# A change to a kernel

A Trainium2 kernel in raw Bass for eight cores. Each change is traced through the code before it is run; then its result is given, and at the end why.

## The inputs

From the reference program:

~~~python
kernel_name = 'mk_seq_preln_d1_jaxref_2048_1afed4'
def setup_inputs(seed: int = 0):
    np.random.seed(seed)
    _w = jnp.asarray
    def _L0_attn_setup():
        import jax, jax.numpy as jnp
        import numpy as np
        HEADS = 16
        key = jax.random.key(seed)
        ks = jax.random.split(key, 5)
        B, T, D = (2, 2048, 2048)
        s = 0.02
        return {'x': jax.random.normal(ks[0], (B, T, D), dtype=jnp.float32), 'Wq': jax.random.normal(ks[1], (D, D), dtype=jnp.float32) * s, 'Wk': jax.random.normal(ks[2], (D, D), dtype=jnp.float32) * s, 'Wv': jax.random.normal(ks[3], (D, D), dtype=jnp.float32) * s, 'Wo': jax.random.normal(ks[4], (D, D), dtype=jnp.float32) * s}
    _L0_attn_in = _L0_attn_setup()
    def _L0_ffn_setup():
        import jax, jax.numpy as jnp
        import numpy as np
        NORM_EPS = 1e-05
        def _quant_input(x):
            s = 127.0 / jnp.clip(jnp.max(jnp.abs(x), axis=-1, keepdims=True), 1e-05, None)
            return jnp.clip(jnp.round(x * s), -128.0, 127.0) / s
        def _rmsnorm(x, w, eps):
            return x * jax.lax.rsqrt(jnp.mean(x * x, axis=-1, keepdims=True) + eps) * w
        key = jax.random.key(seed)
        k0, k1, k2 = jax.random.split(key, 3)
        dim, hidden = (2048, 5632)
        x = jax.random.normal(k0, (4, 2048, dim), dtype=jnp.float32)
        w13 = jax.random.normal(k1, (2 * hidden, dim), dtype=jnp.float32) * 0.02
        w2 = jax.random.normal(k2, (dim, hidden), dtype=jnp.float32) * 0.02
        norm_w = jnp.ones((hidden,), dtype=jnp.float32)
        return {'x': x, 'w13': w13, 'w2': w2, 'norm_w': norm_w}
    _L0_ffn_in = _L0_ffn_setup()
    _d = {
        "L0_attn_x": _L0_attn_in["x"],
        "L0_attn_Wq": _L0_attn_in["Wq"],
        "L0_attn_Wk": _L0_attn_in["Wk"],
        "L0_attn_Wv": _L0_attn_in["Wv"],
        "L0_attn_Wo": _L0_attn_in["Wo"],
        "L0_ffn_w13": _L0_ffn_in["w13"],
        "L0_ffn_w2": _L0_ffn_in["w2"],
        "L0_ffn_norm_w": _L0_ffn_in["norm_w"],
    }
    _x0 = _d["L0_attn_x"]
    _d["L0_attn_x"] = jax.random.normal(jax.random.fold_in(jax.random.key(seed), 1), (4, 2048, 2048), dtype=_x0.dtype)
    del _x0
    return _d
~~~

## The kernel

This version passes the check below. Parts that the changes do not touch are left out, as marked.

~~~python
import contextlib
import numpy as np
import concourse.bass as bass
import concourse.mybir as mybir
from concourse.alu_op_type import AluOpType
from concourse.bass_utils import run_bass_kernel_spmd
F32 = mybir.dt.float32
BF16 = mybir.dt.bfloat16
AF = mybir.ActivationFunctionType
AX = mybir.AxisListType
ADD = AluOpType.add
SUB = AluOpType.subtract
MUL = AluOpType.mult
MAXOP = AluOpType.max
EPS = 1e-5
MAGIC = 12582912.0
RSCALE = 1.0 / 32.0
T, D, H, F = 2048, 2048, 16, 5632
TQ = T // 2
NB = T // 128
NQB = TQ // 128
DC = D // 128
FB = F // 128
NP = FB // 11
ISC = 1.0 / float(np.sqrt(T))
KIB = 1024
BASE = 16512
STEPS = []
for _i in range(NQB):
    if _i < 4:
        STEPS.append((_i, _i * 128, 512))
    STEPS.append((_i, max(512, _i * 128), TQ))
NS = len(STEPS)
FIRST = [k for k in range(NS) if STEPS[k][1] == STEPS[k][0] * 128]
PRE = []
for _b in range(NB):
    PRE.append([("V", 0, _b)])
    if _b % 4 == 3:
        PRE[_b].append(("K", 0, _b // 4))
        if _b // 4 < 2:
            PRE[_b].append(("Q", 0, _b // 4))
PRE[NB - 1].append(("S", 0, 0))
MAIN = []
for _h in range(H):
    m = []
    if _h < H - 1:
        m += [("K", _h + 1, 0), ("K", _h + 1, 2), ("Q", _h + 1, 0),
              ("Q", _h + 1, 1), ("K", _h + 1, 1), ("K", _h + 1, 3)]
        g = _h // 4
        if g < 3 and _h % 4 < 3:
            lo, hi = ((0, 6), (6, 11), (11, 16))[_h % 4]
            m += [("V", g + 1, b) for b in range(lo, hi)]
            if _h % 4 == 2:
                m.append(("S", g + 1, 0))
    else:
        m += [("O", 0, 0), ("O", 1, 0)]
    MAIN.append(m)
UNITS = {"V": 16, "K": 16, "Q": 16, "S": 14, "O": 15}
TILES = [x for seg in PRE for x in seg] + [x for m in MAIN for x in m]
INDEX = {x: n for n, x in enumerate(TILES)}
def last_index(kind, a):
    return max(n for x, n in INDEX.items() if x[0] == kind and x[1] == a)
def fill_counts(h):
    total = sum(UNITS[x[0]] for x in MAIN[h])
    return [(k + 1) * total // NS - k * total // NS for k in range(NS)]
def tiles_done(h, k):
    upto = sum(fill_counts(h)[:k + 1])
    before = upto - fill_counts(h)[k]
    out, at = [], 0
    for x in MAIN[h]:
        at += UNITS[x[0]]
        if before < at <= upto:
            out.append(x)
    return out
FT = [(0, 0), (1, 0), (0, 1), (1, 1)]
# ... lines 76 to 78 left out
NT = len(FT)
LAST_OF_HALF = [max(t for t in range(NT) if FT[t][1] == hf) for hf in range(2)]
LAST_OF_FB = [max(t for t in range(NT) if FT[t][0] == fb) for fb in range(FB)]
def build_program():
    nc = bass.Bass("TRN2", target_bir_lowering=False)
    xt_d = nc.dram_tensor("xt", [T, D], F32, kind="ExternalInput").ap()
    wqk_d = nc.dram_tensor("wqk", [H, 128, 2 * D], F32, kind="ExternalInput").ap()
    wv_d = nc.dram_tensor("wv", [4, 128, DC * 512], F32, kind="ExternalInput").ap()
    wo_d = nc.dram_tensor("wo", [4, 128, DC * 512], F32, kind="ExternalInput").ap()
    w13_d = nc.dram_tensor("w13", [FB, 128, 2 * D], F32, kind="ExternalInput").ap()
    w2_d = nc.dram_tensor("w2", [4, 128, FB * 512], F32, kind="ExternalInput").ap()
    nw_d = nc.dram_tensor("nw", [128, FB], F32, kind="ExternalInput").ap()
    id_d = nc.dram_tensor("ident", [128, 128], F32, kind="ExternalInput").ap()
    mask_d = nc.dram_tensor("masks", [128, 256], F32, kind="ExternalInput").ap()
    out_d = nc.dram_tensor("out", [TQ, D], F32, kind="ExternalOutput").ap()
    x1sp_d = nc.dram_tensor("x1sp", [TQ, D], F32, kind="ExternalOutput").ap()
    def place(name, offset, cols, dtype):
        return nc.alloc_sbuf_tensor_at(name, [128, cols], dtype, offset=BASE + offset)
    identb = place("identb", 0, 128, BF16)
    identf = place("identf", 256, 128, F32)
    masks = place("masks_sb", 768, 256, F32)
    onesb = place("onesb", 1792, 128, BF16)
    onesf = place("onesf", 2048, 128, F32)
    ind = place("ind", 2560, 64, BF16)
    cnt = place("cnt", 2688, 8, F32)
    epsc = place("epsc", 2720, 1, F32)
    nw = place("nw_sb", 2752, FB, F32)
    nw2 = place("nw2", 3904, FB, F32)
    bst = [place(f"bst{i}", 2944 + 96 * i, 24, F32) for i in range(2)]
    vsuf = [place(f"vsuf{i}", 3136 + 128 * i, 32, F32) for i in range(2)]
    cols = place("cols", 3392, 128, F32)
# ... lines 110 to 130 left out
    wv = place("wv_sb", 116 * KIB, DC * 512, BF16)
# ... lines 132 to 137 left out
    eb = [place(f"eb{i}", (188 + 2 * i) * KIB, 1024, BF16) for i in range(3)]
    xin = [place(f"xin{i}", (68 + 8 * i) * KIB, D, F32) for i in range(3)]
    xhat = [place(f"xhat{i}", (92 + 4 * i) * KIB, D, BF16) for i in range(2)]
    wo = [place("wo0", 100 * KIB, DC * 512, BF16), place("wo1", 116 * KIB, DC * 512, BF16),
          place("wo2", 36 * KIB, DC * 512, BF16), place("wo3", 52 * KIB, DC * 512, BF16)]
    xqfm = place("xqfm", 4 * KIB, DC * TQ, BF16)
    x1s = [place(f"x1s{i}", (148 + 8 * i) * KIB, D, F32) for i in range(3)]
    yb = place("yb", 132 * KIB, D, F32)
    xq = [place(f"xq{i}", (140 + 4 * i) * KIB, D, BF16) for i in range(2)]
    xres = [place(f"xres{i}", (202 + 2 * i) * KIB, 512, F32) for i in range(2)]
    arena = place("arena", 36 * KIB, FB * TQ, BF16)
    mxacc = place("mxacc", 124 * KIB, TQ, F32)
    sqacc = place("sqacc", 128 * KIB, TQ, F32)
    slab = [place(f"slab{i}", o * KIB, 2 * D, BF16) for i, o in enumerate((194, 186, 132, 140))]
    rt = [place(f"rt{i}", (172 + 2 * i) * KIB, 512, F32) for i in range(2)]
    ut = [place(f"ut{i}", (176 + 2 * i) * KIB, 512, F32) for i in range(2)]
# ... lines 154 to 163 left out
    PS = es.enter_context(nc.psum_tensor("PS", [128, 4096], F32))
    PSb = PS[:].bitcast(BF16)
    sem = lambda name: es.enter_context(nc.semaphore(name))
    def bank(b, w=512):
        return PS[:, b * 512: b * 512 + w]
    d_const = sem("d_const")
    d_constb = sem("d_constb")
    d_x = [sem(f"d_x{i}") for i in range(3)]
    d_wv = sem("d_wv")
    d_wqk = [sem(f"d_wqk{i}") for i in range(2)]
    d_wo = [sem(f"d_wo{i}") for i in range(4)]
    d_xres = [sem(f"d_xres{i}") for i in range(2)]
    d_sp = [sem(f"d_sp{i}") for i in range(3)]
    d_w13 = [sem(f"d_w13{i}") for i in range(4)]
    d_w2 = [sem(f"d_w2{i}") for i in range(NW2)]
    d_x1r = [sem(f"d_x1r{i}") for i in range(4)]
    d_out = [sem(f"d_out{i}") for i in range(4)]
    g_const = sem("g_const")
    g_acc = sem("g_acc")
    a_sd = sem("a_sd")
    a_xh = sem("a_xh")
    a_pj = sem("a_pj")
    a_exp = sem("a_exp")
    a_sd2 = sem("a_sd2")
    a_y = sem("a_y")
    a_z = sem("a_z")
    a_r = sem("a_r")
    a_sq = sem("a_sq")
    a_sd4 = sem("a_sd4")
    v_stat = sem("v_stat")
    v_rs = sem("v_rs")
    v_ev = sem("v_ev")
    v_mask = sem("v_mask")
    v_pvu = sem("v_pvu")
    v_att = sem("v_att")
    v_wo = sem("v_wo")
    v_st2 = sem("v_st2")
    v_rs2 = sem("v_rs2")
# ... lines 202 to 212 left out
    p_t = sem("p_t")
    p_pj = sem("p_pj")
    p_s = sem("p_s")
    p_pv = sem("p_pv")
    p_wo = sem("p_wo")
# ... lines 218 to 222 left out
    p_w2 = sem("p_w2")
    ST1_AT, BC1_AT = 5, 11
    PASSES = [(e, hf) for e in range(4) for hf in range(2)]
    blk = es.enter_context(nc.Block())
    @blk.sync
    def sync_program(sy):
        sy.dma_start(xin[0][:], xt_d[0:128, :]).then_inc(d_x[0], 16)
        sy.dma_start(identf[:], id_d[:]).then_inc(d_const, 16)
        sy.dma_start(masks[:], mask_d[:]).then_inc(d_const, 16)
        sy.dma_start(nw[:], nw_d[:]).then_inc(d_const, 16)
        for b in range(1, NB):
            if b >= 3:
                sy.wait_ge(a_xh, b - 2)
            sy.dma_start(xin[b % 3][:], xt_d[b * 128:(b + 1) * 128, :]).then_inc(d_x[b % 3], 16)
        for n in range(NQB * 4):
            tc, e = divmod(n, 4)
            if n >= 2:
                sy.wait_ge(v_wo, n - 1)
            sy.dma_start(xres[n % 2][:], xt_d[tc * 128:(tc + 1) * 128, e * 512:(e + 1) * 512]
                         ).then_inc(d_xres[n % 2], 16)
            if e == 1 and tc >= 1:
                sy.wait_ge(v_wo, 4 * tc)
                sy.dma_start(x1sp_d[(tc - 1) * 128:tc * 128, :], x1s[(tc - 1) % 3][:]
                             ).then_inc(d_sp[(tc - 1) % 3], 16)
        sy.wait_ge(v_wo, 4 * NQB)
        sy.dma_start(x1sp_d[(NQB - 1) * 128:NQB * 128, :], x1s[(NQB - 1) % 3][:]
                     ).then_inc(d_sp[(NQB - 1) % 3], 16)
        for i in range(3):
            sy.wait_ge(d_sp[i], 16 * len(range(i, NQB, 3)))
        sy.wait_ge(p_f, 2 * NT)
        idx = 0
        for p, (e, hf) in enumerate(PASSES):
            for j in range(4):
                tc = hf * 4 + j
                if idx >= 4:
                    sy.wait_ge(v_o, idx - 3)
                sy.dma_start(x1r[idx % 4][:], x1sp_d[tc * 128:(tc + 1) * 128, e * 512:(e + 1) * 512]
                             ).then_inc(d_x1r[idx % 4], 16)
                if idx >= 3:
                    o = idx - 3
                    oe, ohf = PASSES[o // 4]
                    otc = ohf * 4 + o % 4
                    sy.wait_ge(v_o, o + 1)
                    sy.dma_start(out_d[otc * 128:(otc + 1) * 128, oe * 512:(oe + 1) * 512],
                                 ot[o % 4][:]).then_inc(d_out[o % 4], 16)
                idx += 1
        for o in range(idx - 3, idx):
            oe, ohf = PASSES[o // 4]
            otc = ohf * 4 + o % 4
            sy.wait_ge(v_o, o + 1)
            sy.dma_start(out_d[otc * 128:(otc + 1) * 128, oe * 512:(oe + 1) * 512],
                         ot[o % 4][:]).then_inc(d_out[o % 4], 16)
        for i in range(4):
            sy.wait_ge(d_out[i], 16 * (idx // 4))
    @blk.gpsimd
    def gpsimd_program(g):
        g.dma_start(identb[:], id_d[:]).then_inc(d_constb, 16)
        g.dma_start(wv[:], wv_d[0]).then_inc(d_wv, 16)
        g.dma_start(wqk[0][:], wqk_d[0]).then_inc(d_wqk[0], 16)
        g.dma_start(wqk[1][:], wqk_d[1]).then_inc(d_wqk[1], 16)
        g.memset(onesb[:], 1.0)
        g.memset(onesf[:], 1.0)
        g.memset(epsc[:], EPS)
        g.memset(ind[:], 0.0)
        g.drain()
        for i in range(1, NQB):
            g.memset(ind[:, i * 8:i * 8 + i], 1.0)
        for j in range(NQB):
            g.memset(cnt[:, j:j + 1], 128.0 * (NB - 2 - 2 * j))
        g.drain()
        g.memset(cols[:, 126:128], 0.0).then_inc(g_const, 1)
        g.wait_ge(p_pj, last_index("V", 0) + 1)
        g.dma_start(wv[:], wv_d[1]).then_inc(d_wv, 16)
        for h in range(2, H):
            g.wait_ge(p_pj, max(last_index("K", h - 2), last_index("Q", h - 2)) + 1)
            g.dma_start(wqk[h % 2][:], wqk_d[h]).then_inc(d_wqk[h % 2], 16)
            if h in (4, 8):
                g.wait_ge(p_pj, last_index("V", h // 4) + 1)
                g.dma_start(wv[:], wv_d[h // 4 + 1]).then_inc(d_wv, 16)
            if h == 12:
                g.wait_ge(p_pj, last_index("V", 3) + 1)
                g.dma_start(wo[1][:], wo_d[1]).then_inc(d_wo[1], 16)
            if h == 13:
                g.wait_ge(p_pv, 12 * NS)
                g.dma_start(wo[0][:], wo_d[0]).then_inc(d_wo[0], 16)
        g.wait_ge(p_pj, max(last_index("K", H - 1), last_index("Q", H - 1)) + 1)
        g.dma_start(wo[2][:], wo_d[2]).then_inc(d_wo[2], 16)
        g.dma_start(wo[3][:], wo_d[3]).then_inc(d_wo[3], 16)
        g.wait_ge(p_pv, H * NS)
        g.dma_start(slab[0][:], w13_d[0]).then_inc(d_w13[0], 16)
        g.wait_ge(v_att, 2 * H)
        g.dma_start(slab[1][:], w13_d[1]).then_inc(d_w13[1], 16)
        g.wait_ge(p_t2, 2 * NQB)
        g.dma_start(slab[2][:], w13_d[2]).then_inc(d_w13[2], 16)
        g.dma_start(slab[3][:], w13_d[3]).then_inc(d_w13[3], 16)
        for t, (fb, hf) in enumerate(FT):
# ... lines 319 to 322 left out
            else:
                g.wait_ge(g_acc, t)
                g.tensor_tensor(acc, acc, sq[t % 2][:], op=ADD).then_inc(g_acc, 1)
            for nxt in range(4, FB):
                if LAST_OF_FB[nxt - 4] == t:
                    g.wait_ge(p_f, 2 * t + 2)
                    g.dma_start(slab[nxt % 4][:], w13_d[nxt]).then_inc(d_w13[nxt % 4], 16)
            if t in (40, 44):
                pc = (t - 40) // 4
                g.wait_ge(v_xq, 2 * NQB)
                for i in range(3):
                    g.wait_ge(d_sp[i], 16 * len(range(i, NQB, 3)))
                g.dma_start(w2s[pc][:], w2_d[0][:, pc * 5632:(pc + 1) * 5632]).then_inc(d_w2[pc], 16)
        for pc in range(2, 4 * NP):
# ... lines 337 to 349 left out
    def tensor_program(t):
        def project(n):
            kind, a, b = TILES[n]
            pb = n % 2
            if n >= 2:
                t.wait_ge(a_pj, n - 1)
            if kind == "V":
                t.wait_ge(d_wv, 16 * (a + 1))
                if a == 0:
                    t.wait_ge(v_ev, 2 * b + 2)
                for c in range(DC):
                    ins = t.matmul(bank(pb), lnx[:, c * T + b * 128:c * T + b * 128 + 128],
                                   wv[:, c * 512:c * 512 + 512], start=(c == 0), stop=(c == DC - 1))
                    if c == DC - 1:
                        ins.then_inc(p_pj, 1)
                    yield
            elif kind in ("K", "Q"):
                t.wait_ge(d_wqk[a % 2], 16 * (a // 2 + 1))
                if a == 0:
                    t.wait_ge(v_ev, 8 * b + 8)
                w0 = D if kind == "K" else 0
                for c in range(DC):
                    ins = t.matmul(bank(pb), wqk[a % 2][:, w0 + c * 128:w0 + c * 128 + 128],
                                   lnx[:, c * T + b * 512:c * T + b * 512 + 512],
                                   start=(c == 0), stop=(c == DC - 1))
                    if c == DC - 1:
                        ins.then_inc(p_pj, 1)
                    yield
            elif kind == "S":
                t.wait_ge(a_pj, n)
                k = 0
                for hh in range(4):
                    for i in range(1, NQB):
                        for blkno in (i, NQB + i):
                            ins = t.matmul(PS[:, pb * 512 + hh * 8:pb * 512 + hh * 8 + 8],
                                           vt[a % 2][:, blkno * 512 + hh * 128:blkno * 512 + hh * 128 + 128],
                                           ind[:, i * 8:i * 8 + 8],
                                           start=(k == 0), stop=(k == 55), skip_group_check=True)
                            k += 1
                            if k == 56:
                                ins.then_inc(p_pj, 1)
                            if k % 4 == 0:
                                yield
            else:
                t.wait_ge(d_wo[a], 16)
                t.wait_ge(v_att, 2 * (H - 2) + 1)
                for c in range(DC - 1):
                    t.matmul(bank(pb), att[:, c * TQ:c * TQ + 128],
                             wo[a][:, c * 512:c * 512 + 512], start=(c == 0), stop=False)
                    yield
        def transposes1(b):
            t.wait_ge(a_xh, b + 1)
            if b >= 2:
                t.wait_ge(v_ev, 2 * b - 2)
            for half in range(2):
                bo = (4 + 2 * (b % 2) + half) * 1024
                for i in range(8):
                    c = half * 8 + i
                    ins = t.transpose(PSb[:, bo + i * 128:bo + i * 128 + 128],
                                      xhat[b % 2][:, c * 128:c * 128 + 128], identb[:])
                ins.then_inc(p_t, 1)
        t.wait_ge(d_constb, 16)
        t.wait_ge(g_const, 1)
        transposes1(0)
        n = 0
        for b in range(NB):
            if b + 1 < NB:
                transposes1(b + 1)
            for _ in PRE[b]:
                for _u in project(n):
                    pass
                n += 1
        def fill_stream(first):
            for m in range(first, len(TILES)):
                yield from project(m)
        stream = fill_stream(n)
        for h in range(H):
            hh, vb = h % 4, vt[(h // 4) % 2]
            for k, (i, lo, hi) in enumerate(STEPS):
                K = h * NS + k
                w = hi - lo
                half = lo // 512
                if k == 0:
                    t.wait_ge(a_pj, max(last_index("K", h), last_index("Q", h)) + 1)
                    if h % 4 == 0:
                        t.wait_ge(a_pj, INDEX[("S", h // 4, 0)] + 1)
                t.wait_ge(a_exp, K)
                t.matmul(bank(2, w), kf[h % 2][:, i * 128:i * 128 + 128],
                         qf[h % 2][:, lo:hi], start=True, stop=True)
                t.matmul(bank(3, w), kf[h % 2][:, TQ + i * 128:TQ + i * 128 + 128],
                         qf[h % 2][:, lo:hi], start=True, stop=True).then_inc(p_s, 1)
                for _ in range(fill_counts(h)[k]):
                    next(stream)
                t.wait_ge(a_exp, K + 1)
                if i == 0 and h >= 1:
                    t.wait_ge(v_pvu, 2 * h - 1 + half)
                o0 = lo - half * 512
                last = (i == (3 if half == 0 else 7))
                e = eb[K % 3]
                for x in range(2):
# ... lines 450 to 457 left out
        def transposes2(tc):
            t.wait_ge(v_xqr, tc + 1)
            if tc >= 2:
                t.wait_ge(v_xq, 2 * tc - 2)
            else:
                t.wait_ge(v_pvu, 2 * H)
            for half in range(2):
                bo = (4 + 2 * (tc % 2) + half) * 1024
                for i in range(8):
                    c = half * 8 + i
                    ins = t.transpose(PSb[:, bo + i * 128:bo + i * 128 + 128],
                                      xq[tc % 2][:, c * 128:c * 128 + 128], identb[:])
                ins.then_inc(p_t2, 1)
        for tc in range(NQB):
            for e in range(4):
                n = tc * 4 + e
                t.wait_ge(d_wo[e], 16)
                if n in (2, 3):
                    t.wait_ge(a_exp, H * NS)
                if n >= 4:
                    t.wait_ge(v_wo, n - 3)
                for c in range(DC - 1 if n < 2 else 0, DC):
                    if c == DC - 1:
                        t.wait_ge(v_att, 2 * H - 1 if tc < 4 else 2 * H)
                    elif c == 0:
                        t.wait_ge(v_att, 2 * H - 3 if tc < 4 else 2 * H - 2)
                    ins = t.matmul(bank(n % 4), att[:, c * TQ + tc * 128:c * TQ + tc * 128 + 128],
                                   wo[e][:, c * 512:c * 512 + 512], start=(c == 0), stop=(c == DC - 1))
                ins.then_inc(p_wo, 1)
            if tc >= 1:
                transposes2(tc - 1)
        def stats_transposes(hf, b0):
            t.wait_ge(v_mx, LAST_OF_HALF[hf] + 1)
            for j in range(4):
                t.transpose(PS[:, b0 * 512 + j * 128:b0 * 512 + j * 128 + 128],
                            mxacc[:, hf * 512 + j * 128:hf * 512 + j * 128 + 128], identf[:])
            t.wait_ge(g_acc, LAST_OF_HALF[hf] + 1)
            for j in range(4):
                ins = t.transpose(PS[:, (b0 + 1) * 512 + j * 128:(b0 + 1) * 512 + j * 128 + 128],
                                  sqacc[:, hf * 512 + j * 128:hf * 512 + j * 128 + 128], identf[:])
            ins.then_inc(p_st, 1)
        def broadcast(hf, b0):
            t.wait_ge(v_dg, hf + 1)
            t.matmul(bank(b0), onesf[:], dg[:], start=True, stop=True).then_inc(p_bc, 1)
        t.wait_ge(d_const, 48)
        for ti, (fb, hf) in enumerate(FT):
            b0 = 2 * (ti % 4)
            t.wait_ge(d_w13[fb % 4], 16 * (fb // 4 + 1))
            t.wait_ge(v_xq, NQB if hf == 0 else 2 * NQB)
            if ti < 2:
                t.wait_ge(v_wo, 4 * NQB)
            elif ti < 4:
                t.wait_ge(v_xq, 2 * NQB)
            else:
                t.wait_ge(a_r, ti - 3)
                t.wait_ge(v_u, ti - 3)
            if ti == NT - 1:
                t.wait_ge(v_bc, 1)
            for x in range(2):
                for c in range(DC):
                    ins = t.matmul(bank(b0 + x), slab[fb % 4][:, x * D + c * 128:x * D + c * 128 + 128],
                                   xqfm[:, c * TQ + hf * 512:c * TQ + hf * 512 + 512],
                                   start=(c == 0), stop=(c == DC - 1))
                ins.then_inc(p_f, 1)
            if ti == 0:
                transposes2(NQB - 1)
            if ti == NT - 3:
                stats_transposes(0, 6)
            if ti == NT - 2:
                broadcast(0, 6)
        for p, (e, hf) in enumerate(PASSES):
            if p == 0:
# ... lines 530 to 535 left out
            order = ([(f, j) for f in range(FB) for j in range(4)] if p < len(PASSES) - 1
                     else [(f, j) for j in range(4) for f in range(FB)])
            for f, j in order:
                pc = e * NP + f // 11
# ... lines 540 to 561 left out
    def scalar_program(s):
        def evacuate(x):
            kind, a, b = x
            n = INDEX[x]
            pb = n % 2
            s.wait_ge(p_pj, n + 1)
            if kind == "V":
                s.activation(vt[a % 2][:, b * 512:b * 512 + 512], bank(pb), AF.Copy).then_inc(a_pj, 1)
            elif kind == "K":
                s.activation(kf[a % 2][:, b * 512:b * 512 + 512], bank(pb), AF.Copy).then_inc(a_pj, 1)
            elif kind == "Q":
                s.activation(qf[a % 2][:, b * 512:b * 512 + 512], bank(pb), AF.Copy).then_inc(a_pj, 1)
            else:
                if a >= 2:
                    s.wait_ge(v_pvu, 8 * (a - 1))
                s.activation(vsuf[a % 2][:], bank(pb, 32), AF.Copy).then_inc(a_pj, 1)
        s.wait_ge(g_const, 1)
        for b in range(NB + 2):
            if b < NB:
                s.wait_ge(v_stat, b + 1)
                s.activation(sd[b % 2], mv[b % 2][:, 1:2], AF.Sqrt, bias=epsc[:]).then_inc(a_sd, 1)
                s.wait_ge(v_rs, b + 1)
                if b >= 2:
                    s.wait_ge(p_t, 2 * b - 2)
                s.activation(xhat[b % 2][:], xin[b % 3][:], AF.Identity, bias=nmr[b % 2],
                             scale=rstd[b % 2]).then_inc(a_xh, 1)
            if b >= 2:
                for x in PRE[b - 2]:
                    evacuate(x)
        for h in range(H):
            for k, (i, lo, hi) in enumerate(STEPS):
                K = h * NS + k
                w = hi - lo
                s.wait_ge(p_s, K + 1)
                if k in FIRST:
                    s.wait_ge(v_mask, h * NQB + i + 1)
                if K >= 3:
                    s.wait_ge(p_pv, K - 2)
# ... lines 600 to 605 left out
        for tc in range(NQB):
            s.wait_ge(v_st2, tc + 1)
            s.activation(sd[tc % 2], mv[tc % 2][:, 1:2], AF.Sqrt, bias=epsc[:]).then_inc(a_sd2, 1)
            s.wait_ge(v_rs2, tc + 1)
            if tc >= 1:
                s.wait_ge(v_xqr, tc)
            s.activation(yb[:], x1s[tc % 3][:], AF.Identity, bias=nmr[tc % 2],
                         scale=rstd[tc % 2]).then_inc(a_y, 1)
            s.wait_ge(v_s1, tc + 1)
            s.activation(yb[:], yb[:], AF.Copy, scale=s1[tc % 2]).then_inc(a_z, 1)
        def square(ti):
            fb, hf = FT[ti]
            s.wait_ge(v_g, ti + 1)
            if ti >= 2:
                s.wait_ge(g_acc, ti - 1)
                s.wait_ge(v_mx, ti - 1)
            s.activation(sq[ti % 2][:], arena[:, fb * TQ + hf * 512:fb * TQ + hf * 512 + 512],
                         AF.Square).then_inc(a_sq, 1)
        for ti in range(NT):
            s.wait_ge(p_f, 2 * ti + 1)
            if ti >= 2:
                s.wait_ge(v_g, ti - 1)
            s.activation(rt[ti % 2][:], bank(2 * (ti % 4)), AF.Relu, scale=RSCALE).then_inc(a_r, 1)
            if ti >= 1:
                square(ti - 1)
            if ti == NT - 2:
                s.wait_ge(v_ms, 1)
                s.activation(mt4, mx4, AF.Sqrt)
                s.activation(sd4, ms4, AF.Sqrt, bias=epsc[:]).then_inc(a_sd4, 1)
        square(NT - 1)
        s.wait_ge(v_ms, 2)
        s.activation(mt4, mx4, AF.Sqrt)
        s.activation(sd4, ms4, AF.Sqrt, bias=epsc[:]).then_inc(a_sd4, 1)
    @blk.vector
    def vector_program(v):
        lnx3 = lnx[:].rearrange("p (c w) -> p c w", w=T)
        v.wait_ge(g_const, 1)
        v.wait_ge(d_const, 48)
        v.tensor_tensor(nw2[:], nw[:], nw[:], op=MUL)
        def evac_t1(b):
            for half in range(2):
                v.wait_ge(p_t, 2 * b + half + 1)
                bo = (4 + 2 * (b % 2) + half) * 1024
                v.tensor_copy(lnx3[:, half * 8:half * 8 + 8, b * 128:b * 128 + 128],
                              PSb[:, bo:bo + 1024].rearrange("p (c w) -> p c w", w=128)).then_inc(v_ev, 1)
        def moments(x, i, landed):
            for e in range(4):
                landed(e)
                v.bn_stats(bst[i][:, 6 * e:6 * e + 6], x[:, e * 512:e * 512 + 512])
            v.drain()
            return v.bn_aggr(mv[i], bst[i][:])
        def shift_scale(i):
            v.reciprocal(rstd[i], sd[i])
            v.drain()
            return v.scalar_tensor_tensor(nmr[i], mv[i][:, 0:1], -1.0, rstd[i], op0=MUL, op1=MUL)
        for b in range(NB):
            v.wait_ge(d_x[b % 3], 16 * (b // 3 + 1))
            if b >= 2:
                v.wait_ge(a_xh, b - 1)
            moments(xin[b % 3], b % 2, lambda e: None).then_inc(v_stat, 1)
            if b >= 1:
                evac_t1(b - 1)
            v.wait_ge(a_sd, b + 1)
            shift_scale(b % 2).then_inc(v_rs, 1)
        evac_t1(NB - 1)
        def head_sums(h, half):
            g = h // 4
            last = 6 if half == 0 else NS - 1
            v.wait_ge(p_pv, h * NS + last + 1)
            if h % 4 == 0:
                v.wait_ge(a_pj, INDEX[("S", g, 0)] + 1)
            suf = vsuf[g % 2][:, (h % 4) * 8 + half * 4:(h % 4) * 8 + half * 4 + 4]
            v.tensor_tensor(pvu[half][:].rearrange("p (j w) -> p j w", w=128),
                            bank(4 + half).rearrange("p (j w) -> p j w", w=128),
                            suf.unsqueeze(2).to_broadcast([128, 4, 128]), op=ADD)
            v.tensor_tensor(zs[half][:].rearrange("p (j w) -> p j w", w=128),
                            bank(6 + half).rearrange("p (j w) -> p j w", w=128),
                            cnt[:, half * 4:half * 4 + 4].unsqueeze(2).to_broadcast([128, 4, 128]),
                            op=ADD).then_inc(v_pvu, 1)
        def head_recip(half, piece):
            if piece == 0:
                v.drain()
            v.reciprocal(rz[half][:, piece * 256:piece * 256 + 256],
                         zs[half][:, piece * 256:piece * 256 + 256])
        def head_out(h, half):
            v.drain()
            v.tensor_tensor(att[:, h * TQ + half * 512:h * TQ + half * 512 + 512],
                            pvu[half][:], rz[half][:], op=MUL).then_inc(v_att, 1)
        mask3 = masks[:].rearrange("p (x w) -> p x w", x=2)
        for h in range(H):
            for k, (i, lo, hi) in enumerate(STEPS):
                if k not in FIRST:
                    continue
                v.wait_ge(p_s, h * NS + k + 1)
                s3 = PS[:, 1024:2048].rearrange("p (x w) -> p x w", x=2)[:, :, 0:128]
                v.tensor_tensor(s3, s3, mask3, op=MUL).then_inc(v_mask, 1)
                if i == 0 and h >= 1:
                    head_sums(h - 1, 1)
# ... lines 704 to 717 left out
        def evac_t2(tc):
            xq3 = xqfm[:].rearrange("p (c w) -> p c w", w=TQ)
            for half in range(2):
                v.wait_ge(p_t2, 2 * tc + half + 1)
                bo = (4 + 2 * (tc % 2) + half) * 1024
                v.tensor_copy(xq3[:, half * 8:half * 8 + 8, tc * 128:tc * 128 + 128],
                              PSb[:, bo:bo + 1024].rearrange("p (c w) -> p c w", w=128)).then_inc(v_xq, 1)
        def row_scale(tc):
            v.wait_ge(a_y, tc + 1)
            v.reduce_max(mx1, yb[:], axis=AX.X, apply_absolute_value=True)
            v.drain()
            v.tensor_scalar(rs1[:, tc:tc + 1], mx1, EPS, 1.0 / 127.0, op0=MAXOP, op1=MUL)
            v.drain()
            v.reciprocal(s1[tc % 2], rs1[:, tc:tc + 1]).then_inc(v_s1, 1)
        def round_row(tc):
            v.wait_ge(a_z, tc + 1)
            if tc >= 2:
                v.wait_ge(p_t2, 2 * tc - 2)
            v.tensor_scalar(xq[tc % 2][:], yb[:], MAGIC, MAGIC, op0=ADD, op1=SUB).then_inc(v_xqr, 1)
        for tc in range(NQB):
            x1 = x1s[tc % 3]
            for e in range(4):
                n = tc * 4 + e
                v.wait_ge(p_wo, n + 1)
                v.wait_ge(d_xres[n % 2], 16 * (n // 2 + 1))
                if e == 0 and tc >= 3:
                    v.wait_ge(a_y, tc - 2)
                    v.wait_ge(d_sp[tc % 3], 16 * (tc // 3))
                v.tensor_tensor(x1[:, e * 512:e * 512 + 512], bank(n % 4), xres[n % 2][:],
                                op=ADD).then_inc(v_wo, 1)
                if tc >= 1 and e == 0:
                    row_scale(tc - 1)
                if tc >= 1 and e == 1:
                    round_row(tc - 1)
                v.wait_ge(v_wo, n + 1)
                v.bn_stats(bst[tc % 2][:, 6 * e:6 * e + 6], x1[:, e * 512:e * 512 + 512])
            v.drain()
            v.bn_aggr(mv[tc % 2], bst[tc % 2][:]).then_inc(v_st2, 1)
            v.wait_ge(a_sd2, tc + 1)
            shift_scale(tc % 2).then_inc(v_rs2, 1)
            if tc >= 1:
                evac_t2(tc - 1)
        row_scale(NQB - 1)
        round_row(NQB - 1)
        v.drain()
        v.tensor_tensor(t3, rs1, rs1, op=MUL)
        v.drain()
        v.scalar_tensor_tensor(t3, t3, 1.0 / (RSCALE * RSCALE), rs1, op0=MUL, op1=MUL)
        def gate(ti):
            fb, hf = FT[ti]
            g0 = arena[:, fb * TQ + hf * 512:fb * TQ + hf * 512 + 512]
            v.wait_ge(a_r, ti + 1)
            v.wait_ge(p_f, 2 * ti + 2)
            v.tensor_tensor(ut[ti % 2][:], bank(2 * (ti % 4) + 1), rt[ti % 2][:], op=MUL).then_inc(v_u, 1)
            if ti >= 1:
                peak(ti - 1)
            v.wait_ge(v_u, ti + 1)
            v.tensor_tensor(g0, ut[ti % 2][:], rt[ti % 2][:], op=MUL).then_inc(v_g, 1)
        def peak(ti):
            fb, hf = FT[ti]
            acc = mxacc[:, hf * 512:hf * 512 + 512]
            v.wait_ge(a_sq, ti + 1)
            if fb == 0:
                v.tensor_scalar(acc, sq[ti % 2][:], nw2[:, 0:1], None, op0=MUL).then_inc(v_mx, 1)
            else:
                v.wait_ge(v_mx, ti)
                v.scalar_tensor_tensor(acc, sq[ti % 2][:], nw2[:, fb:fb + 1], acc,
                                       op0=MUL, op1=MAXOP).then_inc(v_mx, 1)
        def scales(hf, b0):
            h4 = slice(hf * 4, hf * 4 + 4)
# ... lines 788 to 792 left out
            v.drain()
            v.tensor_tensor(ms4, ms4, t3[:, h4], op=MUL).then_inc(v_ms, 1)
            v.wait_ge(a_sd4, hf + 1)
            v.reciprocal(ri4, sd4)
# ... lines 797 to 812 left out
        def spread(hf, b0):
            v.wait_ge(p_bc, hf + 1)
            v.tensor_copy(sbc[:, hf * 512:hf * 512 + 512], bank(b0)).then_inc(v_bc, 1)
        nq = [0]
        def quantize(hf, f0, f1):
            for f in range(f0, f1 + 1):
                g0 = lambda x: arena[:, x * TQ + hf * 512:x * TQ + hf * 512 + 512]
                if f < f1:
                    v.scalar_tensor_tensor(zt[(hf * FB + f) % 3][:], g0(f), nw[:, f:f + 1],
                                           sbc[:, hf * 512:hf * 512 + 512], op0=MUL, op1=MUL)
                if f > f0:
                    v.drain()
                    v.tensor_scalar(g0(f - 1), zt[(hf * FB + f - 1) % 3][:], MAGIC, MAGIC,
                                    op0=ADD, op1=SUB).then_inc(v_q, 1)
                    nq[0] += 1
        def result(idx):
            p = idx // 4
            e, hf = PASSES[p]
            j = idx % 4
            tc = hf * 4 + j
            v.wait_ge(p_o, idx + 1)
            v.wait_ge(d_x1r[idx % 4], 16 * (idx // 4 + 1))
            if idx >= 4:
                v.wait_ge(d_out[idx % 4], 16 * (idx // 4))
            v.scalar_tensor_tensor(ot[idx % 4][:], bank(4 * (p % 2) + j), rs2[:, tc:tc + 1],
                                   x1r[idx % 4][:], op0=MUL, op1=ADD).then_inc(v_o, 1)
        gate(0)
        evac_t2(NQB - 1)
        for ti in range(1, NT - 2):
# ... lines 842 to 862 left out
_PROG = []
def _get_prog():
    if not _PROG:
        _PROG.append(build_program())
    return _PROG[0]
def make_inputs(x, Wq, Wk, Wv, Wo, w13, w2, norm_w, n_cores=8):
    def rows_to_partitions(w, n):
        c = w.shape[0] // 128
        return np.ascontiguousarray(
            w.reshape(c, 128, w.shape[1] // n, n).transpose(2, 1, 0, 3)
        ).reshape(w.shape[1] // n, 128, c * n)
    wqk = np.ascontiguousarray(np.concatenate(
        [rows_to_partitions(Wq, 128), rows_to_partitions(Wk, 128)], axis=2))
    wv = rows_to_partitions(Wv, 512)
# ... lines 877 to 881 left out
    nw = np.ascontiguousarray(np.asarray(norm_w).reshape(FB, 128).T)
# ... lines 883 to 914 left out
~~~

## The check

Each version is built for the chip and then run in the instruction-level simulator with its race detector on. The run must end, and the outputs must be finite and agree with the reference within bounds. A version can fail by a data race, a semaphore race, a deadlock, NaN or inf, wrong values, a read of memory that it has not written, or a refusal by the build. The simulator fills memory that was never written with NaN and refuses most reads of bytes that still belong to an earlier tile.

## Change 1, to the kernel above

~~~diff
--- before.py
+++ after.py
@@ -39,19 +39,18 @@
         PRE[_b].append(("K", 0, _b // 4))
         if _b // 4 < 2:
             PRE[_b].append(("Q", 0, _b // 4))
-PRE[NB - 1].append(("S", 0, 0))
 MAIN = []
 for _h in range(H):
     m = []
     if _h < H - 1:
         m += [("K", _h + 1, 0), ("K", _h + 1, 2), ("Q", _h + 1, 0),
               ("Q", _h + 1, 1), ("K", _h + 1, 1), ("K", _h + 1, 3)]
+        if _h % 4 == 0:
+            m.insert(1, ("S", _h // 4, 0))
         g = _h // 4
         if g < 3 and _h % 4 < 3:
             lo, hi = ((0, 6), (6, 11), (11, 16))[_h % 4]
             m += [("V", g + 1, b) for b in range(lo, hi)]
-            if _h % 4 == 2:
-                m.append(("S", g + 1, 0))
     else:
         m += [("O", 0, 0), ("O", 1, 0)]
     MAIN.append(m)
@@ -144,7 +143,6 @@
     x1s = [place(f"x1s{i}", (148 + 8 * i) * KIB, D, F32) for i in range(3)]
     yb = place("yb", 132 * KIB, D, F32)
     xq = [place(f"xq{i}", (140 + 4 * i) * KIB, D, BF16) for i in range(2)]
-    xres = [place(f"xres{i}", (202 + 2 * i) * KIB, 512, F32) for i in range(2)]
     arena = place("arena", 36 * KIB, FB * TQ, BF16)
     mxacc = place("mxacc", 124 * KIB, TQ, F32)
     sqacc = place("sqacc", 128 * KIB, TQ, F32)
@@ -169,16 +167,17 @@
     d_const = sem("d_const")
     d_constb = sem("d_constb")
     d_x = [sem(f"d_x{i}") for i in range(3)]
+    d_wv0 = [sem(f"d_wv0{i}") for i in range(4)]
     d_wv = sem("d_wv")
+    d_x0 = [sem(f"d_x0{i}") for i in range(4)]
     d_wqk = [sem(f"d_wqk{i}") for i in range(2)]
     d_wo = [sem(f"d_wo{i}") for i in range(4)]
-    d_xres = [sem(f"d_xres{i}") for i in range(2)]
+    d_xr = [sem(f"d_xr{i}") for i in range(3)]
     d_sp = [sem(f"d_sp{i}") for i in range(3)]
     d_w13 = [sem(f"d_w13{i}") for i in range(4)]
     d_w2 = [sem(f"d_w2{i}") for i in range(NW2)]
     d_x1r = [sem(f"d_x1r{i}") for i in range(4)]
     d_out = [sem(f"d_out{i}") for i in range(4)]
-    g_const = sem("g_const")
     g_acc = sem("g_acc")
     a_sd = sem("a_sd")
     a_xh = sem("a_xh")
@@ -190,6 +189,7 @@
     a_r = sem("a_r")
     a_sq = sem("a_sq")
     a_sd4 = sem("a_sd4")
+    v_const = sem("v_const")
     v_stat = sem("v_stat")
     v_rs = sem("v_rs")
     v_ev = sem("v_ev")
@@ -226,27 +226,30 @@
     blk = es.enter_context(nc.Block())
     @blk.sync
     def sync_program(sy):
-        sy.dma_start(xin[0][:], xt_d[0:128, :]).then_inc(d_x[0], 16)
-        sy.dma_start(identf[:], id_d[:]).then_inc(d_const, 16)
-        sy.dma_start(masks[:], mask_d[:]).then_inc(d_const, 16)
-        sy.dma_start(nw[:], nw_d[:]).then_inc(d_const, 16)
+        for e in range(4):
+            sy.dma_start(xin[0][:, e * 512:e * 512 + 512], xt_d[0:128, e * 512:e * 512 + 512]
+                         ).then_inc(d_x0[e], 16)
         for b in range(1, NB):
             if b >= 3:
                 sy.wait_ge(a_xh, b - 2)
+            if b == 4:
+                sy.dma_start(identf[:], id_d[:]).then_inc(d_const, 16)
+                sy.dma_start(masks[:], mask_d[:]).then_inc(d_const, 16)
+                sy.dma_start(nw[:], nw_d[:]).then_inc(d_const, 16)
             sy.dma_start(xin[b % 3][:], xt_d[b * 128:(b + 1) * 128, :]).then_inc(d_x[b % 3], 16)
-        for n in range(NQB * 4):
-            tc, e = divmod(n, 4)
-            if n >= 2:
-                sy.wait_ge(v_wo, n - 1)
-            sy.dma_start(xres[n % 2][:], xt_d[tc * 128:(tc + 1) * 128, e * 512:(e + 1) * 512]
-                         ).then_inc(d_xres[n % 2], 16)
-            if e == 1 and tc >= 1:
-                sy.wait_ge(v_wo, 4 * tc)
-                sy.dma_start(x1sp_d[(tc - 1) * 128:tc * 128, :], x1s[(tc - 1) % 3][:]
-                             ).then_inc(d_sp[(tc - 1) % 3], 16)
-        sy.wait_ge(v_wo, 4 * NQB)
-        sy.dma_start(x1sp_d[(NQB - 1) * 128:NQB * 128, :], x1s[(NQB - 1) % 3][:]
-                     ).then_inc(d_sp[(NQB - 1) % 3], 16)
+        sy.wait_ge(p_pj, max(last_index("K", H - 1), last_index("Q", H - 1)) + 1)
+        for tc in range(2):
+            sy.dma_start(x1s[tc][:], xt_d[tc * 128:(tc + 1) * 128, :]).then_inc(d_xr[tc], 16)
+        sy.wait_ge(p_s, H * NS)
+        sy.dma_start(x1s[2][:], xt_d[256:384, :]).then_inc(d_xr[2], 16)
+        for tc in range(NQB):
+            sy.wait_ge(v_wo, 4 * tc + 4)
+            sy.dma_start(x1sp_d[tc * 128:(tc + 1) * 128, :], x1s[tc % 3][:]).then_inc(d_sp[tc % 3], 16)
+            if tc + 3 < NQB:
+                sy.wait_ge(a_y, tc + 1)
+                sy.wait_ge(d_sp[tc % 3], 16 * (tc // 3 + 1))
+                sy.dma_start(x1s[tc % 3][:], xt_d[(tc + 3) * 128:(tc + 4) * 128, :]
+                             ).then_inc(d_xr[tc % 3], 16)
         for i in range(3):
             sy.wait_ge(d_sp[i], 16 * len(range(i, NQB, 3)))
         sy.wait_ge(p_f, 2 * NT)
@@ -277,20 +280,12 @@
     @blk.gpsimd
     def gpsimd_program(g):
         g.dma_start(identb[:], id_d[:]).then_inc(d_constb, 16)
-        g.dma_start(wv[:], wv_d[0]).then_inc(d_wv, 16)
+        for q in range(4):
+            g.dma_start(wv[:, q * 2048:(q + 1) * 2048],
+                        wv_d[0][:, q * 2048:(q + 1) * 2048]).then_inc(d_wv0[q], 16)
         g.dma_start(wqk[0][:], wqk_d[0]).then_inc(d_wqk[0], 16)
+        g.wait_ge(p_pj, 8)
         g.dma_start(wqk[1][:], wqk_d[1]).then_inc(d_wqk[1], 16)
-        g.memset(onesb[:], 1.0)
-        g.memset(onesf[:], 1.0)
-        g.memset(epsc[:], EPS)
-        g.memset(ind[:], 0.0)
-        g.drain()
-        for i in range(1, NQB):
-            g.memset(ind[:, i * 8:i * 8 + i], 1.0)
-        for j in range(NQB):
-            g.memset(cnt[:, j:j + 1], 128.0 * (NB - 2 - 2 * j))
-        g.drain()
-        g.memset(cols[:, 126:128], 0.0).then_inc(g_const, 1)
         g.wait_ge(p_pj, last_index("V", 0) + 1)
         g.dma_start(wv[:], wv_d[1]).then_inc(d_wv, 16)
         for h in range(2, H):
@@ -354,10 +349,13 @@
             if n >= 2:
                 t.wait_ge(a_pj, n - 1)
             if kind == "V":
-                t.wait_ge(d_wv, 16 * (a + 1))
-                if a == 0:
+                if a > 0:
+                    t.wait_ge(d_wv, 16 * a)
+                else:
                     t.wait_ge(v_ev, 2 * b + 2)
                 for c in range(DC):
+                    if a == 0 and c % 4 == 0:
+                        t.wait_ge(d_wv0[c // 4], 16)
                     ins = t.matmul(bank(pb), lnx[:, c * T + b * 128:c * T + b * 128 + 128],
                                    wv[:, c * 512:c * 512 + 512], start=(c == 0), stop=(c == DC - 1))
                     if c == DC - 1:
@@ -376,7 +374,7 @@
                         ins.then_inc(p_pj, 1)
                     yield
             elif kind == "S":
-                t.wait_ge(a_pj, n)
+                t.wait_ge(a_pj, last_index("V", a) + 1)
                 k = 0
                 for hh in range(4):
                     for i in range(1, NQB):
@@ -409,7 +407,7 @@
                                       xhat[b % 2][:, c * 128:c * 128 + 128], identb[:])
                 ins.then_inc(p_t, 1)
         t.wait_ge(d_constb, 16)
-        t.wait_ge(g_const, 1)
+        t.wait_ge(v_const, 1)
         transposes1(0)
         n = 0
         for b in range(NB):
@@ -432,7 +430,7 @@
                 if k == 0:
                     t.wait_ge(a_pj, max(last_index("K", h), last_index("Q", h)) + 1)
                     if h % 4 == 0:
-                        t.wait_ge(a_pj, INDEX[("S", h // 4, 0)] + 1)
+                        t.wait_ge(a_pj, last_index("V", h // 4) + 1)
                 t.wait_ge(a_exp, K)
                 t.matmul(bank(2, w), kf[h % 2][:, i * 128:i * 128 + 128],
                          qf[h % 2][:, lo:hi], start=True, stop=True)
@@ -484,7 +482,7 @@
                     ins = t.matmul(bank(n % 4), att[:, c * TQ + tc * 128:c * TQ + tc * 128 + 128],
                                    wo[e][:, c * 512:c * 512 + 512], start=(c == 0), stop=(c == DC - 1))
                 ins.then_inc(p_wo, 1)
-            if tc >= 1:
+            if 1 <= tc < NQB - 1:
                 transposes2(tc - 1)
         def stats_transposes(hf, b0):
             t.wait_ge(v_mx, LAST_OF_HALF[hf] + 1)
@@ -505,7 +503,7 @@
             t.wait_ge(d_w13[fb % 4], 16 * (fb // 4 + 1))
             t.wait_ge(v_xq, NQB if hf == 0 else 2 * NQB)
             if ti < 2:
-                t.wait_ge(v_wo, 4 * NQB)
+                t.wait_ge(v_wo, 4 * NQB - 2 + 2 * ti)
             elif ti < 4:
                 t.wait_ge(v_xq, 2 * NQB)
             else:
@@ -518,9 +516,11 @@
                     ins = t.matmul(bank(b0 + x), slab[fb % 4][:, x * D + c * 128:x * D + c * 128 + 128],
                                    xqfm[:, c * TQ + hf * 512:c * TQ + hf * 512 + 512],
                                    start=(c == 0), stop=(c == DC - 1))
+                    if ti == 0 and x == 0 and c == 7:
+                        transposes2(NQB - 2)
+                    if ti == 1 and x == 1 and c == 7:
+                        transposes2(NQB - 1)
                 ins.then_inc(p_f, 1)
-            if ti == 0:
-                transposes2(NQB - 1)
             if ti == NT - 3:
                 stats_transposes(0, 6)
             if ti == NT - 2:
@@ -575,7 +575,8 @@
                 if a >= 2:
                     s.wait_ge(v_pvu, 8 * (a - 1))
                 s.activation(vsuf[a % 2][:], bank(pb, 32), AF.Copy).then_inc(a_pj, 1)
-        s.wait_ge(g_const, 1)
+        s.wait_ge(v_const, 1)
+        s.activation(cols[:, 124:125], epsc[:], AF.Sqrt)
         for b in range(NB + 2):
             if b < NB:
                 s.wait_ge(v_stat, b + 1)
@@ -639,9 +640,17 @@
     @blk.vector
     def vector_program(v):
         lnx3 = lnx[:].rearrange("p (c w) -> p c w", w=T)
-        v.wait_ge(g_const, 1)
-        v.wait_ge(d_const, 48)
-        v.tensor_tensor(nw2[:], nw[:], nw[:], op=MUL)
+        v.memset(epsc[:], EPS)
+        v.memset(onesb[:], 1.0)
+        v.memset(onesf[:], 1.0)
+        v.memset(ind[:], 0.0)
+        v.drain()
+        for i in range(1, NQB):
+            v.memset(ind[:, i * 8:i * 8 + i], 1.0)
+        for j in range(NQB):
+            v.memset(cnt[:, j:j + 1], 128.0 * (NB - 2 - 2 * j))
+        v.drain()
+        v.memset(cols[:, 126:128], 0.0).then_inc(v_const, 1)
         def evac_t1(b):
             for half in range(2):
                 v.wait_ge(p_t, 2 * b + half + 1)
@@ -659,15 +668,20 @@
             v.drain()
             return v.scalar_tensor_tensor(nmr[i], mv[i][:, 0:1], -1.0, rstd[i], op0=MUL, op1=MUL)
         for b in range(NB):
-            v.wait_ge(d_x[b % 3], 16 * (b // 3 + 1))
             if b >= 2:
                 v.wait_ge(a_xh, b - 1)
-            moments(xin[b % 3], b % 2, lambda e: None).then_inc(v_stat, 1)
+            if b == 0:
+                moments(xin[0], 0, lambda e: v.wait_ge(d_x0[e], 16)).then_inc(v_stat, 1)
+            else:
+                v.wait_ge(d_x[b % 3], 16 * (b // 3 + (b % 3 > 0)))
+                moments(xin[b % 3], b % 2, lambda e: None).then_inc(v_stat, 1)
             if b >= 1:
                 evac_t1(b - 1)
             v.wait_ge(a_sd, b + 1)
             shift_scale(b % 2).then_inc(v_rs, 1)
         evac_t1(NB - 1)
+        v.wait_ge(d_const, 48)
+        v.tensor_tensor(nw2[:], nw[:], nw[:], op=MUL)
         def head_sums(h, half):
             g = h // 4
             last = 6 if half == 0 else NS - 1
@@ -739,12 +753,9 @@
             for e in range(4):
                 n = tc * 4 + e
                 v.wait_ge(p_wo, n + 1)
-                v.wait_ge(d_xres[n % 2], 16 * (n // 2 + 1))
-                if e == 0 and tc >= 3:
-                    v.wait_ge(a_y, tc - 2)
-                    v.wait_ge(d_sp[tc % 3], 16 * (tc // 3))
-                v.tensor_tensor(x1[:, e * 512:e * 512 + 512], bank(n % 4), xres[n % 2][:],
-                                op=ADD).then_inc(v_wo, 1)
+                v.wait_ge(d_xr[tc % 3], 16 * (tc // 3 + 1))
+                v.tensor_tensor(x1[:, e * 512:e * 512 + 512], bank(n % 4),
+                                x1[:, e * 512:e * 512 + 512], op=ADD).then_inc(v_wo, 1)
                 if tc >= 1 and e == 0:
                     row_scale(tc - 1)
                 if tc >= 1 and e == 1:
~~~

### Trace

1. The diff, in order.
- Tile lists: S leaves PRE[15] and the h%4==2 segments and enters MAIN[0], [4], [8], [12] at position 1.
- `xres` and `d_xres` go. `d_xr`, `d_wv0`, `d_x0` and `v_const` come, and `g_const` goes.
- Sync: xin[0] loads in four pieces, the constants load at b==4, and x1s is preloaded with x rows.
- Pool: wv[0] loads in four pieces, wqk[1] waits for `p_pj` 8, and the memsets leave.
- Tensor: V, S, head and ti waits change. transposes2(6) and (7) move into ti=0 and ti=1.
- Scalar: one early Sqrt into `cols[:, 124:125]`.
- Vector: memsets arrive, d_x counts change, nw2 moves, and the residual add becomes in place on x1s.

2. Tile numbering. PRE holds 16 V + 4 K + 2 Q = 22 tiles, formerly 23. MAIN[0..14] hold 90 K/Q, 48 V and 4 S. ("O",0,0) is therefore tile 22+90+48+4 = 164, as before (23+90+48+3). Its bank is 164%2 = 0 and O(1) takes bank 1, which matches `bank(n % 4)` for n=0,1 in the output loop.

3. Does S read vt too early? S(0) is tile 23, after K(1,0)=22. It waits for `a_pj` ≥ last_index("V",0)+1 = 21, because V(0,15) is tile 20. `t.wait_ge(a_pj, n - 1)` gives 22, so bank 1 is free of tile 21. The old wait of n existed because the last V was the tile immediately before S; that no longer holds. S(1) in MAIN[4] needs V(1), which finishes in MAIN[2]; S(3) in MAIN[12] needs V(3), which finishes in MAIN[10].

4. Is vt overwritten under S? V(2) goes to vt[0] from MAIN[4], while S(0) reads it in MAIN[0]. V(g+1) now comes after S(g) in the same segment and uses the other vt slot. No overlap arises.

5. vsuf. S(2) rewrites vsuf[0] after `v_pvu` ≥ 8, that is heads 0..3 at two increments each; S(3) needs 16, heads 4..7. Both are met well before MAIN[8] and MAIN[12]. The reader `head_sums(h, 0)` at h%4==0 waits for INDEX[S]+1. In head 0 the segment has 96+14+96 = 206 units over 12 steps, so S ends at unit 30, in step 1. The half-0 sum needs step 6, so tensor and scalar never wait for it in a ring. The exact evacuation lines in scalar are left out, but `tiles_done` drives them from the same lists.

6. The head wait becomes last_index("V", g)+1, which covers the vt data needed by the value matmuls. Bank reuse of 4..7 by head 0 is still behind K(0,3), which waits for `v_ev` 32.

7. Startup loads. d_x[0] no longer counts b=0: b=3 gives 16*(1+0)=16, b=6 gives 32; b=1 gives 16, b=4 gives 32, b=2 gives 16. These match one increment per issued load. xin[0] pieces have a semaphore each, waited before each bn_stats. Scalar reads xin[0] after v_stat and v_rs, so after all four. The Trainium skill's DMA page asks for one semaphore per transfer in flight, since partial counts mix; the pieces of d_x0 and d_wv0 obey that.

8. wv pieces: 8192/4 = 2048 columns = four c blocks, and `d_wv0[c // 4]` is waited at c = 0, 4, 8, 12. Later groups wait for `16 * a` on d_wv, with loads a=1,2,3 giving 16, 32, 48. The wqk[1] load waits for `p_pj` 8; the first eight tiles (V0..V3, K, Q, V4, V5) use only wqk[0], already issued, so no deadlock follows.

9. Constants. Vector writes epsc, onesb, onesf and ind, drains, writes the ind columns and cnt, drains, then increments `v_const`. Tensor and scalar wait for it. masks, nw and identf now arrive at b==4: nw2 and the mask multiply follow `v.wait_ge(d_const, 48)`, and identf is used after tensor's own d_const wait. The assignment of `cols` column 124 is left out; the added write happens before any statistic is computed, so a later owner would overwrite it.

10. x1s preload. Removed with xres: the vector waits `a_y, tc - 2` and d_sp. Sync now takes both: after `v_wo` 4tc+4 it spills, waits for `a_y` tc+1 and d_sp 16*(tc//3+1), then loads row block tc+3. `a_y` follows v_rs2, which follows the bn_stats reads. For tc=0: d_sp[0]=16, load of block 3, d_xr[0]=32, matching the vector's wait 16*(3//3+1)=32. Last, tc=4 loads block 7 into slot 1, d_xr[1]=48, and vector waits for 16*(2+1)=48.

11. Is the first preload over live bytes? x1s[0..1] span 148..164 KiB and load once the last K/Q projection is done; x1s[2] spans 164..172 KiB and loads after `p_s` H*NS. The placements at those offsets are left out; the two waits fit wqk (16 KiB) and operands of the score matmuls (8 KiB) being there: wqk is last read by K/Q(15), those operands by the score matmuls. Nothing printed contradicts this.

12. In-place add: one PSUM input, one fp32 SBUF input and an identical output range, legal for VectorE, whose PSUM rule allows one PSUM tensor input. `v.wait_ge(v_wo, n + 1)` still precedes bn_stats.

13. Does moving transposes2(6) lock up? Vector at tc=7 ends in evac_t2(6), needing p_t2 14. Tensor ti=0 needs v_xq 8 (evac_t2(0..3), done) and v_wo 30, which vector reaches before that point. After c==7, transposes2(6) waits for v_xqr 7, raised by round_row(6) at tc=7, e=1, and v_xq 10, from evac_t2(4). All precede evac_t2(6). transposes2(7) in ti=1 waits for v_xqr 8, which vector raises after evac_t2(6) and row_scale(7); scalar's a_y 8 needs v_rs2 8 and v_xqr 7. gate(0) needs p_f 2, raised by ti=0 alone, before evac_t2(7). No ring closes.

14. Do the inserted transposes harm the open sums? Bank 0 is open in ti=0 while banks 4,5 are written; bank 3 is open in ti=1 while banks 6,7 are written. The PSUM page of the Trainium skill limits a clear to the bank written, so the sums keep their bits. Banks 0,1 need n=28,29 consumed, v_wo 30; banks 2,3 need 32. ti=2 uses banks 4,5 behind v_xq 16. `ins` in transposes2 is a local name, so p_f still goes on c=15.

15. slab[2..3] cover yb and xq and still wait for p_t2 16; round_row(7) has finished with yb by then. ti=0..3 use only slabs 0 and 1.

16. Weighing: every printed new count closes. The riskiest access is the x1s preload over earlier tiles, closed by `sy.wait_ge(p_pj, ...)` and `sy.wait_ge(p_s, H * NS)` as far as the print reaches, and for reloads by `sy.wait_ge(a_y, tc + 1)` with the d_sp wait. The forecast is a pass; the remaining doubt lies in the unseen placements.

Verdict before the run: it passes the check (chance of passing: 87 in 100).

### Result

The version passed the check. It also gave the right result on a Trainium2 chip.

## Why change 1 passed

A near version failed with a data race:

~~~text
RaceCondition: Single-core race (core 0)
WRITE(slab0_100) without proper synchronization with prior op WRITE(xres0_94) that updates d_xres0 to 16, but this WRITE only waited on d_xres0 >= 0. Both are SDMA packets (numbered per (queue, engine) ring, over the whole run, in the order their producers registered them): prior is packets on HWDGE queue of SP (qSPDynamicHW) engines 0,1,2,3,4,5,6,7,8,9,10,11,12,13,14,15 (#22 on engine 0); current is packets on SWDGE queue 0 (qPoolDynamic) engines 0,1,2,3,4,5,6,7,8,9,10,11,12,13,14,15 (#28 on engine 0): different DMA queues, and nothing but a waited semaphore orders packets across queues. Reme [cut]
[cut]
~~~

From that version to this one (the hunks that bear on the fault; one other is left out):

~~~diff
--- before.py
+++ after.py
@@ -144,5 +144,4 @@
     yb = place("yb", 132 * KIB, D, F32)
     xq = [place(f"xq{i}", (140 + 4 * i) * KIB, D, BF16) for i in range(2)]
-    xres = [place(f"xres{i}", (200 + 2 * i) * KIB, 512, F32) for i in range(3)]
     arena = place("arena", 36 * KIB, FB * TQ, BF16)
     mxacc = place("mxacc", 124 * KIB, TQ, F32)
@@ -239,17 +238,17 @@
                 sy.dma_start(nw[:], nw_d[:]).then_inc(d_const, 16)
             sy.dma_start(xin[b % 3][:], xt_d[b * 128:(b + 1) * 128, :]).then_inc(d_x[b % 3], 16)
-        for n in range(NQB * 4):
-            tc, e = divmod(n, 4)
-            if n >= 3:
-                sy.wait_ge(v_wo, n - 2)
-            sy.dma_start(xres[n % 3][:], xt_d[tc * 128:(tc + 1) * 128, e * 512:(e + 1) * 512]
-                         ).then_inc(d_xres[n % 3], 16)
-            if e == 1 and tc >= 1:
-                sy.wait_ge(v_wo, 4 * tc)
-                sy.dma_start(x1sp_d[(tc - 1) * 128:tc * 128, :], x1s[(tc - 1) % 3][:]
-                             ).then_inc(d_sp[(tc - 1) % 3], 16)
-        sy.wait_ge(v_wo, 4 * NQB)
-        sy.dma_start(x1sp_d[(NQB - 1) * 128:NQB * 128, :], x1s[(NQB - 1) % 3][:]
-                     ).then_inc(d_sp[(NQB - 1) % 3], 16)
+        sy.wait_ge(p_pj, max(last_index("K", H - 1), last_index("Q", H - 1)) + 1)
+        for tc in range(2):
+            sy.dma_start(x1s[tc][:], xt_d[tc * 128:(tc + 1) * 128, :]).then_inc(d_xr[tc], 16)
+        sy.wait_ge(p_s, H * NS)
+        sy.dma_start(x1s[2][:], xt_d[256:384, :]).then_inc(d_xr[2], 16)
+        for tc in range(NQB):
+            sy.wait_ge(v_wo, 4 * tc + 4)
+            sy.dma_start(x1sp_d[tc * 128:(tc + 1) * 128, :], x1s[tc % 3][:]).then_inc(d_sp[tc % 3], 16)
+            if tc + 3 < NQB:
+                sy.wait_ge(a_y, tc + 1)
+                sy.wait_ge(d_sp[tc % 3], 16 * (tc // 3 + 1))
+                sy.dma_start(x1s[tc % 3][:], xt_d[(tc + 3) * 128:(tc + 4) * 128, :]
+                             ).then_inc(d_xr[tc % 3], 16)
         for i in range(3):
             sy.wait_ge(d_sp[i], 16 * len(range(i, NQB, 3)))
@@ -755,10 +754,7 @@
                 n = tc * 4 + e
                 v.wait_ge(p_wo, n + 1)
-                v.wait_ge(d_xres[n % 3], 16 * (n // 3 + 1))
-                if e == 0 and tc >= 3:
-                    v.wait_ge(a_y, tc - 2)
-                    v.wait_ge(d_sp[tc % 3], 16 * (tc // 3))
-                v.tensor_tensor(x1[:, e * 512:e * 512 + 512], bank(n % 4), xres[n % 3][:],
-                                op=ADD).then_inc(v_wo, 1)
+                v.wait_ge(d_xr[tc % 3], 16 * (tc // 3 + 1))
+                v.tensor_tensor(x1[:, e * 512:e * 512 + 512], bank(n % 4),
+                                x1[:, e * 512:e * 512 + 512], op=ADD).then_inc(v_wo, 1)
                 if tc >= 1 and e == 0:
                     row_scale(tc - 1)
~~~

The residual rows are where this change could most easily have broken. `slab[0]` starts at 194 KiB and takes 2·2048·2 bytes, so it ends at 202 KiB. The near version placed `xres` from `(200 + 2 * i) * KIB`, so `xres[0]`, at 200 to 202 KiB, lay inside it. Its loads came from the SP queue, while `g.dma_start(slab[0][:], w13_d[0])` waited only for `g.wait_ge(p_pv, H * NS)` and never for `d_xres`.

The message names exactly that pair: `WRITE(slab0_100)` after `WRITE(xres0_94)`, with `d_xres0 >= 0`. The rule is the message's own: only a waited semaphore orders packets across queues. The skill's DMA page agrees. The original kernel avoided the overlap by starting `xres` at 202 KiB.

The passing version deletes `xres` and loads x rows into `x1s`, at 148 to 172 KiB. The four slabs cover 132 to 148 and 186 to 202 KiB, so nothing is shared.

The reuse of `x1s` is then held by `sy.wait_ge(a_y, tc + 1)` and `sy.wait_ge(d_sp[tc % 3], 16 * (tc // 3 + 1))` before each reload, and by the `d_xr` wait before the in-place add. The first preload stands behind the `p_pj` and `p_s` waits. What lay under it is left out.

The trace in hindsight. The forecast was right. Step 10 carried most of it, by following the `a_y` and `d_sp` waits to sync and recounting `d_xr`. Step 1 only listed that `xres` goes, and steps 11 and 15 never compared `x1s` with `slab[0]` and `slab[1]`; in the near version it was `xres[0]` that lay inside `slab[0]`.

Step 3 is false for group 0: "the last V was the tile immediately before S", but `K(0,3)` stood between. Step 9's "happens before any statistic is computed" has no line behind it: scalar waits only for `v_const`, which does not order it against vector's statistics.

Step 11 guessed at the earlier buffers at 148 to 172 KiB, and step 9 left the owner of column 124 open. The result reports no fault at either place.

To carry over. When a load's landing buffer is moved or gains a slot, add up its byte range against every later buffer filled from another DMA queue; where they overlap, look for a wait on the work that consumed it, which itself waited for the earlier load's own semaphore.
